# A change to a kernel

A Trainium2 kernel in raw Bass for eight cores. Each change is traced through the code before it is run; then its result is given, and at the end why.

## The inputs

From the reference program:

~~~python
kernel_name = 'mk_flamingo_gated_d2_seqx_r4_c130c2'
~~~

The reference program's inputs, by name, type and shape, before any split over the cores:

~~~text
x: float32 [2, 512, 256]
ctx_1024: float32 [2, 1024, 256]
fside_1x1xSxS2_0: float32 [1, 1, 512, 1024]
mask_BxSxS2_bf1: bool [2, 512, 1024]
g_xattn: float32 [2]
g_ffn: float32 [2]
L0_xattn_wq: float32 [256, 256]
L0_xattn_bq: float32 [256]
L0_xattn_wk: float32 [256, 256]
L0_xattn_bk: float32 [256]
L0_xattn_wv: float32 [256, 256]
L0_xattn_bv: float32 [256]
L0_xattn_wo: float32 [256, 256]
L0_xattn_bo: float32 [256]
L0_ffn_ternary_weight: int32 [256, 256]
L0_ffn_bias: float32 [256]
L0_ffn_act_scale: float32 []
L1_xattn_Wq: float32 [1024, 256]
L1_xattn_Wk: float32 [1024, 256]
L1_xattn_Wv: float32 [1024, 256]
L1_xattn_Wp: float32 [256, 1024]
L1_ffn_gate_w: float32 [1024, 256]
L1_ffn_up_w: float32 [1024, 256]
L1_ffn_down_w: float32 [256, 1024]
L1_ffn_s_in: float32 [1]
L1_ffn_s_in_down: float32 [1]
~~~

## The kernel

This version passes the check below. Parts that the changes do not touch are left out, as marked.

~~~python
from contextlib import ExitStack
import concourse.bass as bass
from concourse import mybir
ALU = mybir.AluOpType
ACT = mybir.ActivationFunctionType
AX = mybir.AxisListType
F32 = mybir.dt.float32
F32R = mybir.dt.float32r
BF16 = mybir.dt.bfloat16
FP8 = mybir.dt.float8e4
U8 = mybir.dt.uint8
U32 = mybir.dt.uint32
I32 = mybir.dt.int32
RMAX = bass.bass_isa.ReduceOp.max
P = 128
CORES = 8
B, SQ, SK, D = 2, 512, 1024, 256
QTILES = SQ // P
DC = D // P
KC = SK // P
HEADS = 16
DIM0, DIM1 = 16, 64
PAIRS = HEADS // 2
FF = 1024
BLK = 16
# ... lines 26 to 39 left out
SUB = 512
# ... lines 41 to 47 left out
L0 = Layer("l0", 4, 32, (range(0, 2), range(2, 4), range(4, 6), range(6, 8)))
L1 = Layer("l1", 2, 64, (range(0, 4), range(4, 8)))
FILL = [[] for _ in range(HEADS)]
TURNS = 6
GU_TURNS = 4
FILL[0].append(("V", 0, 3))
for _tp in range(4):
    FILL[2 + _tp].append(("V", 1, _tp))
    FILL[6 + _tp].append(("V", 2, _tp))
    FILL[10 + _tp].append(("V", 3, _tp))
for _p in range(3, PAIRS):
    for _half in range(2):
        FILL[2 * (_p - 3) + _half + 1].append(("K", _p, _half))
IN_PS_O = {("V", 0, 1), ("V", 0, 3), ("K", 3, 0)}
BESIDE_KEYS = {unit for units in FILL for unit in units if unit[0] == "V" and len(units) > 1}
# ... lines 63 to 76 stand in the diff
LATE = [[unit for unit in units if unit[0] == "K"] for units in FILL]
for _t in (1,):
    MIDST[_t], LATE[_t] = LATE[_t], MIDST[_t]
# ... lines 80 to 87 stand in the diff
    loads = dict(x=x, ctxT=ctxT, mask=mask, fside=fside, cols=cols, wq0=wq0, wk0=wk0, wv0=wv0, wo0=wo0,
                 w_tern=w_tern, wq1=wq1, wk1=wk1, wv1=wv1, wp1=wp1, ident=ident)
    with ExitStack() as st:
        T = {}
        def sb(name, shape, dt=F32, stack=st):
            T[name] = stack.enter_context(nc.sbuf_tensor("t_" + name, shape, dt))
            return T[name]
        sb("ident", [P, P])
        ident_bf = sb("ident_bf", [P, P], BF16)
        x_sb = sb("x", [P, D])
        xn = sb("xn", [P, D])
        xnT = sb("xnT", [P, DC, P])
        sb("rows", [P, sum(n for _, n in ROWS)])
        sb("cols", [P, sum(n for _, n in COLS)])
        part_of = {}
        for tile, parts in (("rows", ROWS), ("cols", COLS)):
# ... lines 104 to 107 left out
        s_both = T["rows"][:, 5:7]
        tg, s_act, s_in_, s_down, bo_sb, bf_sb = (part_of[n] for n, _ in ROWS)
        bk_sb, bq_sb, side_sb, bv_sb = (part_of[n] for n, _ in COLS)
# ... lines 111 to 130 left out
        with ExitStack() as here:
            ctx = sb("ctxT", [P, DC, SK], stack=here)
        ctx_lo = sb("ctx_lo", [P, DC, SK], F32R)
        probs = sb("probs", [P, NB, SK])
        with ExitStack() as here:
            wk1_sb = sb("wk1", [P, DC, HEADS * DIM1], stack=here)
            wv1_sb = sb("wv1", [P, DC, HEADS * DIM1], stack=here)
# ... lines 138 to 144 left out
        fside_sb = sb("fside", [P, SK])
        with ExitStack() as here:
# ... lines 147 to 150 left out
            wq0_sb = sb("wq0", [P, DC, D], stack=here)
            with ExitStack() as inner:
                wk0_sb = sb("wk0", [P, DC, D], stack=inner)
# ... lines 154 to 162 left out
        with ExitStack() as here:
            wq1_sb = sb("wq1", [P, DC, HEADS * DIM1], stack=here)
        pt1 = sb("pt1", [P, 2, L1.side, KC, P])
        with ExitStack() as here:
            pt0 = sb("pt0", [P, 2, L0.side, KC, P], stack=here)
            k0 = sb("k0", [P, PAIRS, SK // 2], F32R, here)
# ... lines 169 to 173 left out
            with ExitStack() as inner:
                wv0_sb = sb("wv0", [P, DC, D], stack=inner)
            wv0_lo = sb("wv0_lo", [P, DC, D], F32R, here)
            wo0_sb = sb("wo0", [P, L0.groups, D], stack=here)
            mask_u8 = sb("mask", [P, SK], U8, here)
# ... lines 179 to 202 left out
        ps_s = st.enter_context(nc.psum_tensor("ps_s", [P, 2, SK], F32))
        ps_t = st.enter_context(nc.psum_tensor("ps_t", [P, 2, 512], F32))
        ps_o = st.enter_context(nc.psum_tensor("ps_o", [P, 512], F32))
        ps_j = st.enter_context(nc.psum_tensor("ps_j", [P, 512], F32))
        def sem(name):
            return st.enter_context(nc.semaphore(name))
        G = {n: sem("s_" + n) for n in (
            "warm", "clock", "q0tokens", "q0four", "wk0part", "wv0hi", "wv0lo", "maskbias", "zeroed", "identbf", "tanh", "var", "sd", "xn", "xnT", "dve",
            "k0", "k0hi", "k0lo", "q0", "q0raw", "q0hi", "q0scaled", "q0lo", "v0act", "v0dve",
            "y0", "res0", "turn_rec", "xint", "turn_int", "xintT", "ff0", "turn_x",
            "k1", "k1hi", "k1lo", "parthi", "parthi1", "ctxlo", "part", "q1", "q1hi", "q1lo", "j", "v1out",
# ... lines 214 to 220 stand in the diff
            for L in (L0, L1)}
        block = st.enter_context(nc.Block())
        def blocks(v):
            return v.rearrange("p (b e) -> p b e", e=BLK)
        def spread(v, n):
            return v.unsqueeze(2).to_broadcast([P, n // BLK, BLK])
        def part_tiles(i):
            name, c, half = PARTS[i]
            cols = slice(half * 512, (half + 1) * 512)
            return [v[:, c, cols] for v in {"ctx": (ctx, ctx_hi, ctx_lo), "wk1": (wk1_sb, wk1_hi, wk1_lo),
                                            "wv1": (wv1_sb, wv1_hi, wv1_lo)}[name]]
        def keys_bank0(c, half):
            return ps_s[:, 0, half * 512:(half + 1) * 512] if c == 0 else (ps_o, ps_j)[half][:, :]
# ... lines 234 to 244 left out
        def turn_bank(L, t, half):
            if L is L1 or t < OWN_BANKS:
                return ps_t[:, half, :], (t - 1, half)
            i = 2 * (t - OWN_BANKS) + half
            bank = (ps_t[:, 0, :], ps_t[:, 1, :], ps_j[:, :])[i % 3]
            if i >= 3:
                return bank, (OWN_BANKS + (i - 3) // 2, (i - 3) % 2)
            return bank, (OWN_BANKS - 1, i) if i < 2 else None
# ... lines 253 to 264 left out
        banks = {"j": ps_j[:, :], "o": ps_o[:, :], "t": ps_t[:, 0, :], "s0": ps_s[:, 1, 0:512], "s1": ps_s[:, 1, 512:1024]}
        def early_bank(p, half):
            return ps_s[:, p, half * 512:(half + 1) * 512] if p < 2 else (ps_j, ps_o)[half][:, :]
        def bank_of(L, unit):
            if unit[0] == "W":
                return ("j", "s0", "s1", "o", "o", "j")[unit[1]]
            if L is L0:
                return "jo"[unit[2] % 2]
            if unit in BESIDE_KEYS:
                return "t"
            return "o" if unit in IN_PS_O else "j"
        @block.sync
# ... lines 277 to 289 stand in the diff
                        for part, (src, made) in enumerate(((k0_hi, "k0hi"), (k0_lo, "k0lo"))):
                            sp.wait_ge(G[made], 2 * c + half + 1)
                            at = 2 * w * half + w * part
                            sp.dma_start(k0[at:at + w, p, :].bitcast(F32),
# ... lines 294 to 303 stand in the diff
                sp.dma_start(w_raw[:, m, :], w_ff[:, m, :]).then_inc(LD[name], 16)
            sp.wait_ge(G["k1hi"], 2 * PAIRS)
            load("wp1")
            sp.wait_ge(G["final"], 1)
            sp.dma_start(out, x_sb[:, :]).then_inc(G["out"], 16)
            sp.wait_ge(G["out"], 16)
        @block.gpsimd
        def _(pool):
            pool.memset(clock[:, :], 1.0).then_inc(G["clock"], 1)
            pool.memset(warm[:, :], 1.0).then_inc(G["warm"], 1)
            pool.memset(v0[:, :, :, :], 0.0).then_inc(G["zeroed"], 1)
            pool.wait_ge(LD["ident"], 16)
            pool.tensor_scalar(ident_bf[:, :], T["ident"][:, :], 1.0, 0.0, ALU.mult, ALU.add
# ... lines 317 to 325 stand in the diff
                if i == 6:
# ... lines 327 to 351 stand in the diff
            pool.wait_ge(G["part"], 2)
            for h in range(2):
                pool.wait_ge(G["q0hi"], 3 + h)
                if h:
                    pool.wait_ge(G["q0lo"], 3)
                hi, lo = (q[:, h, 4:8, :].rearrange("p n q -> p (n q)") for q in (q0_hi, q0_lo))
                pool.tensor_scalar(scaled, q0_raw[:, 512:1024], side_sb[:, h:h + 1], 0.0, ALU.mult, ALU.add
                                   ).then_inc(G["q0scaled"], 1)
                pool.wait_ge(G["q0scaled"], h + 1)
                pool.tensor_tensor(lo, scaled, hi.bitcast(F32), ALU.subtract).then_inc(G["q0lo"], 1)
            pool.wait_ge(G["q0lo"], 4)
            def spread_reciprocals(L, g):
# ... lines 364 to 367 left out
                elif L is L1:
# ... lines 369 to 373 left out
            for g in range(L0.groups):
                for i in SPLIT[g]:
                    split(i)
                spread_reciprocals(L0, g)
            for i in SPLIT[L0.groups]:
                split(i)
# ... lines 380 to 406 left out
        def _(pe):
            def second_keys0(half):
                keys, bank, name = slice(half * 512, (half + 1) * 512), keys_bank0(1, half), "oj"[half]
                free(name)
                former[name] = G["k0lo"], 3 + half
                terms = [(w[:, c, :], k[:, c, keys]) for w, k in (
                    (wk0_hi, ctx_hi), (wk0_lo[:, :, P:D], ctx_hi), (wk0_hi, ctx_lo)) for c in range(DC)]
                pe.wait_ge(G["parthi1" if half else "parthi"], 2)
                for n, (w, k) in enumerate(terms):
                    if n == 2 * DC:
                        context_split(half)
                    mm = pe.matmul(bank, w, k, start=(n == 0), stop=(n == len(terms) - 1))
                mm.then_inc(G["k0"], 1)
            def context_split(half):
                pe.wait_ge(*((G["part"], 2) if half else (G["ctxlo"], 2)))
            def project_values0(tp):
# ... lines 423 to 425 left out
                for i in range(2):
                    keys = slice((2 * tp + i) * P, (2 * tp + i + 1) * P)
                    terms = [(k[:, c, keys], w[:, c, :]) for c in range(DC)
                             for k, w in ((ctx_hi, wv0_hi), (ctx_hi, wv0_lo), (ctx_lo, wv0_hi))]
                    for n, (k, w) in enumerate(terms):
                        mm = pe.matmul(bank[:, i * D:(i + 1) * D], k, w, start=(n == 0),
                                       stop=(n == len(terms) - 1))
                return mm
            def project_keys1(p, half, bank, cols=slice(0, 512)):
                pe.wait_ge(G["part"], 4 if p < PAIRS // 2 else 8)
                keys = slice(half * 512 + cols.start, half * 512 + cols.stop)
                terms = [(w[:, c, p * P:(p + 1) * P], k[:, c, keys]) for c in range(DC)
                         for w, k in ((wk1_hi, ctx_hi), (wk1_hi, ctx_lo), (wk1_lo, ctx_hi))]
                for n, (w, k) in enumerate(terms):
                    mm = pe.matmul(bank[:, cols], w, k, start=(n == 0), stop=(n == len(terms) - 1))
                return mm
            def project_values1(quad, tp, bank, tiles=range(2)):
                pe.wait_ge(G["part"], 6 if quad < 2 else 10)
                cols = slice(quad * D, (quad + 1) * D)
                for i in tiles:
                    keys = slice((2 * tp + i) * P, (2 * tp + i + 1) * P)
                    terms = [(k[:, c, keys], w[:, c, cols]) for c in range(DC)
                             for k, w in ((ctx_hi, wv1_hi), (ctx_hi, wv1_lo), (ctx_lo, wv1_hi))]
                    for n, (k, w) in enumerate(terms):
                        mm = pe.matmul(bank[:, i * D:(i + 1) * D], k, w, start=(n == 0),
                                       stop=(n == len(terms) - 1))
                return mm
            def turn(bank, pieces, eye):
                for i, piece in enumerate(pieces):
                    mm = pe.transpose(bank[:, i * P:(i + 1) * P], piece, eye)
                return mm
# ... lines 457 to 462 left out
            def fill(L, unit):
                kind, n, part = unit
                name = bank_of(L, unit)
                bank = banks[name]
                free(name)
                if L is L0:
                    mm = project_values0(part)
                    former[name] = (G["v0act"], part + 1) if part < 3 else (G["v0dve"], part - 2)
                elif kind == "K":
                    mm = project_keys1(n, part, bank)
                    former[name] = G["k1lo"], 2 * n + part + 1
                elif kind == "W":
                    mm = turned_weights(n, bank)
                    former[name] = G["wturned"], n + 1
                else:
                    mm = project_values1(n, part, bank)
                    former[name] = G["v1out"], 4 * n + part + 1
                mm.then_inc(G["j"], 1)
            def scores0(t):
# ... lines 482 to 488 left out
                for part, q in enumerate((q0_hi, q0_lo)):
                    for half in range(2):
                        rows = slice(half * P // 2, (half + 1) * P // 2)
                        mm = pe.matmul(ps_s[:, t % 2, half * 512:(half + 1) * 512], q[rows, h, p, :], k0[rows, p, :],
                                       start=(part == 0), stop=(part == 1))
                mm.then_inc(s["scores"], 1)
            def scores1(p):
# ... lines 496 to 501 left out
                for half in range(2):
                    cols = slice(half * 512, (half + 1) * 512)
                    for i, (q, k) in enumerate(terms):
                        for h in range(2):
                            rows = slice(h * DIM1, (h + 1) * DIM1)
                            mm = pe.matmul(ps_s[:, h, cols], q[rows, p, :], k[rows, slot, cols], start=(i == 0),
                                           stop=(i == len(terms) - 1))
                mm.then_inc(s["scores"], 1)
            def turn_probs(L, t):
                s = S[L.name]
                pe.wait_ge(s["exp"], t + 1)
                for half in range(2):
# ... lines 514 to 516 left out
                    elif t == 0:
                        pe.wait_ge(G["q1lo"], half + 1)
                    elif before:
# ... lines 520 to 526 left out
            def weigh_values(L, g, chunks):
# ... lines 528 to 530 left out
                if chunks and chunks[0] == 0:
# ... lines 532 to 534 left out
                    elif g and not own:
                        pe.wait_ge(s["attn"], g)
                    elif L is L1:
# ... lines 538 to 546 left out
                for c in chunks or ():
                    for j in range(L.side):
# ... lines 549 to 553 left out
                        mm = pe.matmul(weighed[j * w:(j + 1) * w, :], values, pt[:, g % 2, j, c, :],
                                       start=(c == 0), stop=(c == KC - 1), skip_group_check=True)
                if chunks and chunks[-1] == KC - 1:
                    if not own:
                        pe.wait_ge(s["spread"], g + 1)
                        mm = pe.transpose(divisors, rec_wide[:, g % 2, :], T["ident"][:, :])
                    mm.then_inc(s["pv"], 1)
            def attention0(meanwhile):
                for t in range(3):
                    scores0(t)
                    meanwhile(t)
                for t in range(HEADS):
# ... lines 566 to 573 stand in the diff
            def attention1(meanwhile):
                scores1(0)
                meanwhile()
                for t in range(HEADS):
                    if t % 2 == 0 and t // 2 + 1 < PAIRS:
                        scores1(t // 2 + 1)
                    turn_probs(L1, t)
                    if t < L1.side:
                        for unit in FILL[t]:
                            fill(L1, unit)
                    else:
                        weigh_values(L1, t // L1.side - 1, L1.chunks[t % L1.side])
                        for unit in MIDST[t] + LATE[t]:
                            if bank_of(L1, unit) == "t":
# ... lines 588 to 600 stand in the diff
                turn(ps_t[:, half, :], columns(of), T["ident"][:, :]).then_inc(G["q0"], 1)
            def raise_clock(n, bank=ps_t[:, 1, 0:P]):
                for _ in range(n):
                    pe.matmul(bank, clock[:, :], clock[:, :], start=True, stop=True)
            pe.wait_ge(G["clock"], 1)
            raise_clock(CLOCK[0])
# ... lines 607 to 635 stand in the diff
                project_out0(g)
            project_out0(L0.groups - 1).then_inc(G["y0"], 1)
            def early_keys(p, halves=range(2), parts=range(2)):
                for half in halves:
                    if len(parts) == 2:
                        mm = project_keys1(p, half, early_bank(p, half))
                    else:
                        at, = parts
                        mm = project_keys1(p, half, early_bank(p, half), slice(256 * at, 256 * at + 256))
                    if parts[-1] == 1:
                        mm.then_inc(G["k1"], 1)
            def early_values(tp, tiles):
                name = bank_of(L1, ("V", 0, tp))
# ... lines 649 to 651 left out
                mm = project_values1(0, tp, banks[name], tiles)
                if tiles[-1] == 1:
                    mm.then_inc(G["j"], 1)
# ... lines 655 to 666 left out
            for c in range(DC):
                mm = pe.matmul(ps_t[:, 1, 0:D], x_intT[:, c, :], tern[:, c, :], start=(c == 0), stop=(c == DC - 1))
            mm.then_inc(G["ff0"], 1)
# ... lines 670 to 676 left out
            pe.wait_ge(LD["wq1"], 16)
            pe.wait_ge(G["xnT"], 2)
            for n in range(2):
                for i in range(4):
                    for c in range(DC):
                        at = (4 * n + i) * P
                        mm = pe.matmul(ps_t[:, n, i * P:(i + 1) * P], wq1_sb[:, c, at:at + P], xnT[:, c, :],
                                       start=(c == 0), stop=(c == DC - 1))
                mm.then_inc(G["q1"], 1)
# ... lines 686 to 701 left out
            def project_out(g):
                pe.wait_ge(S["l1"]["attn"], g + 1)
                return pe.matmul(ps_s[:, 0, 0:D], attn[:, g, :], wp1_sb[:, g, :], start=(g == 0),
# ... lines 705 to 707 left out
            pe.wait_ge(LD["wp1"], 16)
# ... lines 709 to 712 left out
            for i in range(GU_TURNS):
                fill(L1, ("W", i, 0))
            pe.wait_ge(G["centred"], 1)
            raise_clock(CLOCK[1])
# ... lines 717 to 720 left out
            for half in range(2):
                for j in range(2):
                    for c in range(DC):
                        mm = pe.matmul(ps_s[:, j, half * 512:(half + 1) * 512], xqT[:, c, :],
                                       guT[:, j, c, half * 512:(half + 1) * 512], start=(c == 0),
                                       stop=(c == DC - 1))
                    mm.then_inc(G["gu"], 1)
            for i in range(GU_TURNS, TURNS):
                fill(L1, ("W", i, 0))
            all_copied(pe, L1, HEADS - 1)
            pe.wait_ge(G["hid"], 2)
            raise_clock(CLOCK[2])
            pe.wait_ge(G["hscale"], 1)
            raise_clock(CLOCK[3])
            pe.wait_ge(G["wturned"], TURNS)
            raise_clock(TCLOCK[0])
            for half in range(2):
                cols = slice(DOWN_AT[half], DOWN_AT[half + 1])
                pe.wait_ge(G["hq%d" % half], 1)
                turn(ps_t[:, half, :].bitcast(BF16), columns(hq[:, cols]), ident_bf[:, :]).then_inc(G["turn_h"], 1)
                raise_clock(TCLOCK[1], ps_s[:, 0, 0:P])
                pe.wait_ge(G["hT%d" % half], 1)
                for c in range(cols.start // P, cols.stop // P):
                    mm = pe.matmul(ps_o[:, 0:D], hT[:, c, :], dnT[:, c, :], start=(c == 0), stop=(c == FF // P - 1))
            mm.then_inc(G["down"], 1)
        @block.scalar
        def _(act):
# ... lines 748 to 757 left out
            def copy_turned(L, t):
# ... lines 759 to 761 left out
                for half in range(2):
                    if copier(L, t, half) == "dve":
                        continue
                    chunks = slice(half * KC // 2, (half + 1) * KC // 2)
# ... lines 766 to 772 left out
            def high_keys0(c, half):
                act.wait_ge(G["k0"], 2 * c + half + 1)
                keys = slice(half * 512, (half + 1) * 512)
                act.activation(k0_hi[:, c, keys], keys_bank0(c, half), ACT.Identity, bias=bk_sb[:, c:c + 1]
                               ).then_inc(G["k0hi"], 1)
            def high_queries0(half):
                act.wait_ge(G["q0raw"], half + 1)
                for h in range(2):
                    act.activation(q0_hi[:, h, 4 * half:4 * half + 4, :].rearrange("p n q -> p (n q)"),
                                   q0_raw[:, half * 512:(half + 1) * 512], ACT.Copy, scale=side_sb[:, h:h + 1]
                                   ).then_inc(G["q0hi"], 1)
            def take_values0(tp):
                act.wait_ge(G["j"], tp + 1)
                if tp == 0:
                    act.wait_ge(G["zeroed"], 1)
                act.activation(v0[:, 2 * tp:2 * tp + 2, :, 0:DIM0].rearrange("p c h d -> p (c h) d"),
# ... lines 789 to 795 stand in the diff
                pairs = ps_j[:, half * P:(half + 1) * P].rearrange("p (n d) -> p n d", n=4)
                act.activation(q0_four[:, 4 * half:4 * half + 4, :, :],
                               pairs.unsqueeze(2).to_broadcast([P, 4, 4, 2 * DIM0]), ACT.Copy).then_inc(G["q0four"], 1)
            act.wait_ge(G["warm"], 1)
            load_table(ACT.Sqrt)
            act.dma_start(T["ident"][:, :], ident).then_inc(LD["ident"], 16)
            act.dma_start(T["cols"][:, :], loads["cols"]).then_inc(LD["cols"], 16)
            deviation()
            load_table(ACT.Exp)
# ... lines 805 to 831 stand in the diff
            load_table(ACT.Sqrt)
            def high_keys1(p, half, bank):
                if p >= K1_SLOTS:
                    act.wait_ge(S["l1"]["scores"], p - K1_SLOTS + 1)
                act.activation(k1_half(k1_hi, p, half), bank, ACT.Copy).then_inc(G["k1hi"], 1)
            def take_early(p, halves=range(2)):
                for half in halves:
                    act.wait_ge(G["k1"], 2 * p + half + 1)
                    high_keys1(p, half, early_bank(p, half))
            taken = [SK // (2 * P)]
            def take(unit):
                kind, n, part = unit
                bank = banks[bank_of(L1, unit)]
                taken[0] += 1
                act.wait_ge(G["j"], taken[0])
                if kind == "K":
                    high_keys1(n, part, bank)
                elif kind == "W":
# ... lines 850 to 854 left out
                else:
                    if n >= 2:
                        act.wait_ge(S["l1"]["pv"], 2 * (n - 2) + 2)
                    act.activation(v1[:, n % 2, 2 * part:2 * part + 2, :].rearrange("p c n -> p (c n)"),
# ... lines 859 to 863 left out
            take(("V", 0, 0))
# ... lines 865 to 867 left out
            take(("V", 0, 1))
# ... lines 869 to 890 left out
            take(("V", 0, 2))
            for t in range(HEADS):
                for unit in LATE[t - 1] if t else []:
                    take(unit)
# ... lines 895 to 899 left out
                for unit in MIDST[t]:
                    take(unit)
# ... lines 902 to 909 left out
            for half in range(2):
                cols = slice(half * 512, (half + 1) * 512)
                act.wait_ge(G["gu"], 2 * half + 1)
                act.activation(sig[:, cols], ps_s[:, 0, cols], ACT.Silu, scale=gsc[:, 3, 0:1]).then_inc(G["silu"], 1)
            for i in range(GU_TURNS, TURNS):
                take(("W", i, 0))
            for half in range(2):
                cols = slice(DOWN_AT[half], DOWN_AT[half + 1])
                act.wait_ge(G["clamped"], half + 1)
                act.activation(power[:, cols], over[:, cols], ACT.Square, scale=SQUARE ** 0.5).then_inc(G["square"], 1)
# ... lines 920 to 924 left out
        def _(dve):
# ... lines 926 to 934 left out
            def done(n):
                dve.wait_ge(G["dve"], n)
            lns = [0]
            def layernorm(centred=None):
# ... lines 939 to 953 left out
                dve.tensor_scalar(xn[:, :], x_sb[:, :], mv[:, 0:1], rs, ALU.subtract, ALU.mult
                                  ).then_inc(G["xn"], 1)
            def maxima(L, t):
# ... lines 957 to 960 left out
                dve.tensor_tensor_reduce(out=probs[:, t % NB, :], in0=ps_s[:, t % 2, :],
# ... lines 962 to 985 left out
                    dve.wait_ge(s["pv"], g + 1)
                then(dve.tensor_copy(attn[:, g, :], divisors))
                if L is L0 and g == L0.groups - 1:
                    meanwhile0()
                    dve.wait_ge(s["pv"], g + 1)
                ins = dve.tensor_tensor(attn[:, g, :], weighed, attn[:, g, :], ALU.mult)
                if L is L0:
                    then(ins)
                    ins = dve.tensor_scalar(attn[:, g, :], attn[:, g, :], bv_sb[:, g:g + 1], None, ALU.add)
                ins.then_inc(s["attn"], 1)
# ... lines 996 to 1003 stand in the diff
                    if t + 3 < HEADS:
                        maxima(L0, t + 3)
                    copy_turned0(t)
                    reciprocals0(t)
                    between0(t)
                take_weighed(L0, L0.groups - 2)
                take_weighed(L0, L0.groups - 1)
            def attention1():
                for t in range(2):
                    maxima(L1, t)
# ... lines 1014 to 1026 left out
            def raw_queries0(half):
                dve.wait_ge(G["q0"], half + 1)
                pairs = slice(4 * half, 4 * half + 4)
                dve.tensor_tensor(q0_raw[:, half * 512:(half + 1) * 512].rearrange("p (n q) -> p n q", q=P),
                                  ps_t[:, half, :].rearrange("p (n q) -> p n q", q=P),
                                  bq_sb[:, pairs].unsqueeze(2).to_broadcast([P, 4, P]), ALU.add
                                  ).then_inc(G["q0raw"], 1)
            def low_queries0(h):
                dve.wait_ge(G["q0hi"], h + 1)
                hi, lo = (q[:, h, 0:4, :].rearrange("p n q -> p (n q)") for q in (q0_hi, q0_lo))
                dve.scalar_tensor_tensor(out=lo, in0=q0_raw[:, 0:512], scalar=side_sb[:, h:h + 1],
                                         in1=hi.bitcast(F32), op0=ALU.mult, op1=ALU.subtract
                                         ).then_inc(G["q0lo"], 1)
            def take_values0(tp):
                dve.wait_ge(G["j"], tp + 1)
                dve.tensor_copy(v0[:, 2 * tp:2 * tp + 2, :, 0:DIM0].rearrange("p c h d -> p (c h) d"),
                                values_bank0(tp).rearrange("p (n d) -> p n d", d=DIM0)).then_inc(G["v0dve"], 1)
            def low_keys0(c, half):
                dve.wait_ge(G["k0hi"], 2 * c + half + 1)
                keys = slice(half * 512, (half + 1) * 512)
                dve.scalar_tensor_tensor(out=k0_lo[:, c, keys], in0=keys_bank0(c, half), scalar=bk_sb[:, c:c + 1],
                                         in1=k0_hi[:, c, keys].bitcast(F32), op0=ALU.add, op1=ALU.subtract
                                         ).then_inc(G["k0lo"], 1)
            def low_keys1(p, half, bank):
                dve.wait_ge(G["k1hi"], 2 * p + half + 1)
                dve.tensor_tensor(k1_half(k1_lo, p, half), bank, k1_half(k1_hi, p, half).bitcast(F32), ALU.subtract
# ... lines 1053 to 1056 left out
            def largest(m, half):
                dve.wait_ge(LD[("gate", "up", "down")[m]], 16)
# ... lines 1059 to 1064 left out
            def residual0():
                for name in ("rows", "w_tern"):
                    dve.wait_ge(LD[name], 16)
# ... lines 1068 to 1071 left out
                                              op0=ALU.mult, op1=ALU.add))
            def scales0():
                then(dve.tensor_scalar(sc[:, 8:9], s_act, 1e-5, None, ALU.max))
                then(dve.reciprocal(sc[:, 9:10], sc[:, 8:9]))
                dve.tensor_scalar(sc[:, 12:13], sc[:, 8:9], 3.0e38, None, ALU.min)
                dve.memset(sc[:, 10:12], 0.0)
                then(dve.tensor_tensor(not_nan[:, :], s_act, s_act, ALU.is_equal))
                dve.copy_predicated(sc[:, 10:11], not_nan[:, :], sc[:, 12:13])
                then(dve.copy_predicated(sc[:, 11:12], not_nan[:, :], sc[:, 9:10]))
            def gates0():
# ... lines 1082 to 1089 stand in the diff
            dve.wait_ge(LD["x"], 16)
            layernorm()
            dve.wait_ge(LD["wk0"], 16)
            dve.tensor_copy(wk0_hi[:, :, :], wk0_sb[:, :, P:D]).then_inc(G["wk0part"], 1)
            dve.wait_ge(G["wk0part"], 1)
# ... lines 1095 to 1111 stand in the diff
            attention0()
            largest(0, 1)
            dve.wait_ge(G["y0"], 1)
            dve.scalar_tensor_tensor(out=x_sb[:, :], in0=ps_j[:, 0:D], scalar=tg[:, 0:1], in1=x_sb[:, :],
                                     op0=ALU.mult, op1=ALU.add).then_inc(G["res0"], 1)
            dve.wait_ge(G["res0"], 1)
            layernorm()
            dve.wait_ge(G["xn"], 2)
            then(dve.tensor_scalar(rnd[:, :], xn[:, :], sc[:, 11:12], QB, ALU.mult, ALU.min))
            then(dve.tensor_scalar(rnd[:, :], rnd[:, :], -QB, ROUND, ALU.max, ALU.add))
            dve.tensor_scalar(x_int[:, :], rnd[:, :], -ROUND, None, ALU.add).then_inc(G["xint"], 1)
# ... lines 1123 to 1129 left out
            def low_queries1(n):
                dve.wait_ge(G["q1hi"], n + 1)
                dve.scalar_tensor_tensor(out=q1_four(q1_lo, n), in0=ps_t[:, n, :], scalar=D ** -0.5,
                                         in1=q1_four(q1_hi, n).bitcast(F32), op0=ALU.mult, op1=ALU.subtract
                                         ).then_inc(G["q1lo"], 1)
            scale_parts = [wblk[:, k, :, :].rearrange("p m b -> p (m b)") for k in range(4)]
            def weight_scales(step):
                _, r1, scale, _ = scale_parts
                low8, least8, high8 = [wblk8[:, k, :] for k in range(3)]
                if step == 1:
                    e4m3_scale(r1, high8, least8)
                    e4m3_low(r1, low8)
                    for m in range(NMAT):
                        of = slice(m * NBLK, (m + 1) * NBLK)
# ... lines 1144 to 1179 left out
            def off_grid(a, square, out):
                return dve.scalar_tensor_tensor(out=out, in0=square, scalar=GRID, in1=a, op0=ALU.add, op1=ALU.subtract)
# ... lines 1182 to 1186 left out
            def weights_to_grid(i):
                m, j = divmod(i, MCOLS // SUB)
                cols = slice(j * SUB, (j + 1) * SUB)
                w, q = w_raw[:, m, cols], w_fp4[:, m, cols]
# ... lines 1191 to 1213 left out
            dve.wait_ge(LD["fside"], 16)
            attention1()
            dve.wait_ge(G["y1"], 1)
            then(dve.scalar_tensor_tensor(out=x_sb[:, :], in0=ps_s[:, 0, 0:D], scalar=tg[:, 1:2], in1=x_sb[:, :],
                                          op0=ALU.mult, op1=ALU.add))
            r0 = blk[:, 0, 0:D // BLK]
            def centre():
                then(dve.tensor_scalar(xn[:, :], x_sb[:, :], mv[:, 0:1], None, ALU.subtract))
# ... lines 1222 to 1227 left out
            def inverse_scales(n, sixth, unscaled):
                r0, r1, _, _, least, inverse = (blk[:, k, 0:n // BLK] for k in range(6))
                _, least8, high8 = (blk8[:, k, 0:n // BLK] for k in range(3))
# ... lines 1231 to 1235 left out
            def block_scales(n):
                _, r1, scale = (blk[:, k, 0:n // BLK] for k in range(3))
                low8, _, high8 = (blk8[:, k, 0:n // BLK] for k in range(3))
# ... lines 1239 to 1247 left out
            done(over_scaled)
# ... lines 1249 to 1251 left out
            halves = slice(0, 512), slice(512, FF)
            def half_blocks(k, half):
                return blk[:, k, half * 512 // BLK:(half + 1) * 512 // BLK]
            for half, cols in enumerate(halves):
                dve.wait_ge(G["gu"], 2 * half + 2)
                dve.wait_ge(G["silu"], half + 1)
                dve.scalar_tensor_tensor(out=hid[:, cols], in0=ps_s[:, 1, cols], scalar=gsc[:, 3, 1:2],
                                         in1=sig[:, cols], op0=ALU.mult, op1=ALU.mult).then_inc(G["hid"], 1)
                dve.wait_ge(G["hid"], half + 1)
                largest_hid = mark(dve.tensor_reduce(half_blocks(0, half), blocks(hid[:, cols]), AX.X, ALU.max,
                                                     apply_absolute_value=True))
            done(largest_hid)
            inverse_scales(FF, sc[:, 4:5], sc[:, 6:7])
            dve.sem_inc(G["hscale"], 1)
            for half in range(2):
                cols = slice(DOWN_AT[half], DOWN_AT[half + 1])
                then(dve.tensor_tensor(blocks(over[:, cols]), blocks(hid[:, cols]),
                                       spread(blk[:, 5, cols.start // BLK:cols.stop // BLK], cols.stop - cols.start),
                                       ALU.mult))
                clamp(over[:, cols]).then_inc(G["clamped"], 1)
            block_scales(FF)
            for half in range(2):
                cols = slice(DOWN_AT[half], DOWN_AT[half + 1])
                dve.wait_ge(G["square"], half + 1)
                then(add_grid(over[:, cols], power[:, cols]))
                then(off_grid(over[:, cols], power[:, cols], grid[:, cols]))
                dve.tensor_tensor(blocks(hq[:, cols]), blocks(grid[:, cols]),
                                  spread(blk[:, 2, cols.start // BLK:cols.stop // BLK], cols.stop - cols.start),
# ... lines 1280 to 1284 left out
            dve.wait_ge(G["down"], 1)
            dve.scalar_tensor_tensor(out=x_sb[:, :], in0=ps_o[:, 0:D], scalar=sc[:, 13:14], in1=x_sb[:, :],
                                     op0=ALU.mult, op1=ALU.add).then_inc(G["final"], 1)
def kernel(**inputs):
# ... lines 1289 to 1308 left out
    shared = {
        "rows": np.concatenate([one_row[n] for n, _ in ROWS]),
        "cols": np.concatenate([by_column[n] for n, _ in COLS], 1),
        "wq0": turned(v["L0_xattn_wq"]), "wk0": turned(v["L0_xattn_wk"]), "wv0": turned(v["L0_xattn_wv"]),
        "wo0": by_partition(wo.reshape(HEADS * L0.width, D)),
        "w_tern": turned(v["L0_ffn_ternary_weight"]),
        "wq1": turned(v["L1_xattn_Wq"]), "wk1": turned(v["L1_xattn_Wk"]), "wv1": turned(v["L1_xattn_Wv"]),
        "wp1": turned(v["L1_xattn_Wp"]),
        "w_ff": np.stack([by_partition(v["L1_ffn_" + n + "_w"]).reshape(P, MCOLS) for n in ("gate", "up", "down")], 1),
        "ident": np.eye(P, dtype=np.float32),
    }
    mask = v["mask_BxSxS2_bf1"].view(np.uint8)
    maps = []
    for core in range(CORES):
        b, tile = divmod(core, QTILES)
        rows = slice(tile * P, (tile + 1) * P)
        own_inputs = {"x": v["x"][b, rows], "ctxT": turned(v["ctx_1024"][b]), "mask": mask[b, rows],
                      "fside": v["fside_1x1xSxS2_0"][0, 0, rows]}
# ... lines 1327 to 1334 left out
~~~

## The check

Each version is built for the chip and then run in the instruction-level simulator with its race detector on. The run must end, and the outputs must be finite and agree with the reference within bounds. A version can fail by a data race, a semaphore race, a deadlock, NaN or inf, wrong values, a read of memory that it has not written, or a refusal by the build. The simulator fills memory that was never written with NaN and refuses most reads of bytes that still belong to an earlier tile. The race detector takes semaphore waits and drains, with what follows from them, as order. Queue order serves between TensorE's matmuls and transposes, except in the row-tile case below; on another engine it does not order a compute instruction's write after an earlier compute instruction's read, whatever the distance. It also counts as data races, when nothing orders them, two engines on one PSUM bank and 32-partition quadrant, reads included; two matmuls from different row tiles of one tiling mode into one bank and quadrant; and two Pool instructions in which different Q7 cores both read or both write the same 16 partitions, the cores being counted from each operand's start partition. A wait on an engine's compute instruction covers its earlier compute instructions. Most reads of SBUF or PSUM bytes last written under another tensor's name are refused, padding included.

## Change 1, to the kernel above

~~~diff
--- before.py
+++ after.py
@@ -63,14 +63,13 @@
 PARTS = [("ctx", c, half) for half in range(2) for c in range(DC)]
 for _half in range(2):
     PARTS += [(m, c, _half) for m in ("wk1", "wv1") for c in range(DC)]
-SPLIT = (range(0), range(4, 6), range(6, 8), range(0), range(8, 12))
+SPLIT = (range(4, 6), range(6, 8), range(8, 10), range(10, 12), range(0))
 QUANT = [[] for _ in range(HEADS)]
 for _i in range(NSUB):
     QUANT[2 + _i].append(_i)
 STEPS = [() for _ in range(HEADS)]
 STEPS[2:6] = (0,), (1, 2), (3,), (4,)
 STEPS[11] = (5,)
-FILL0 = [[("V", 0, 2)], [("V", 0, 3)]] + [[] for _ in range(HEADS - 2)]
 BETWEEN0 = (13, 14, 15)
 TANH0 = 6
 MIDST = [[unit for unit in units if unit[0] == "V"] for units in FILL]
@@ -80,8 +79,9 @@
 ROWS = [("gates", 4), ("act_scale", 1), ("s_in", 1), ("s_in_down", 1), ("bo0", D), ("b_ffn", D)]
 COLS = [("bk0", DC), ("bq0", PAIRS), ("side0", 2), ("bv0", L0.groups)]
 ACT_COPIES = 3
-OWN_BANKS = 3
-CLOCK = (40, 72, 30, 60, 55)
+OWN_BANKS = 2
+CLOCK = (40, 72, 30, 60)
+FRONT_CLOCK = (8, 14, 14)
 TCLOCK = (16, 8)
 DOWN_AT = (0, 640, FF)
 def build(nc, x, ctxT, mask, fside, rows, cols, wq0, wk0, wv0, wo0, w_tern, wq1, wk1, wv1, wp1, w_ff, ident, out):
@@ -214,7 +214,7 @@
             "wblkmax", "gmax", "wscale", "wover", "wsquare", "wgrid", "wfp4",
             "y1", "wturned", "centred", "xq", "turn_xq", "xqT", "gu", "silu", "hid", "hscale", "clamped", "square", "hq0", "hq1", "turn_h", "hT0", "hT1", "down",
             "final", "out")}
-        LD = {n: sem("ld_" + n) for n in [*loads, "rows", "gate", "up", "down"]}
+        LD = {n: sem("ld_" + n) for n in [*loads, "rows", "ctxT0", "ctxT1", "gate", "up", "down"]}
         K0S = [sem("k0_pair%d" % p) for p in range(PAIRS)]
         S = {L.name: {n: sem(f"{L.name}_{n}") for n in (
             "scores", "max", "exp", "rec", "norm", "spread", "turn0", "turn1", "copyact", "copydve", "pv", "attn")}
@@ -277,13 +277,18 @@
         def _(sp):
             def load(name):
                 sp.dma_start(T[name][tuple([slice(None)] * len(T[name].shape))], loads[name]).then_inc(LD[name], 16)
-            for name in ("x", "wk0", "ctxT", "wq0", "wv0", "mask"):
+            for name in ("x", "wq0", "wk0"):
+                load(name)
+            for c in range(DC):
+                sp.dma_start(ctx[:, c, :], ctxT[:, c, :]).then_inc(LD["ctxT%d" % c], 16)
+            for name in ("wv0", "mask"):
                 load(name)
             w = 2 * DIM0
             for c in range(DC):
                 if c:
                     sp.dma_start(T["rows"][:, :], rows.partition_broadcast(P)).then_inc(LD["rows"], 16)
                     load("w_tern")
+                    load("wk1")
                 for i in range(P // w):
                     p = c * (P // w) + i
                     for half in range(2):
@@ -294,10 +299,10 @@
                                          src[i * w:(i + 1) * w, c, half * 512:(half + 1) * 512].bitcast(F32)
                                          ).then_inc(K0S[p], 16)
             load("wo0")
-            load("wk1")
+            load("wv1")
             for p in range(PAIRS):
                 sp.wait_ge(K0S[p], 64)
-            for name in ("wq1", "wv1", "fside"):
+            for name in ("wq1", "fside"):
                 load(name)
             sp.wait_ge(S["l0"]["scores"], HEADS)
             for m, name in enumerate(("gate", "up", "down")):
@@ -317,9 +322,7 @@
                                ).then_inc(G["identbf"], 1)
             def split(i):
                 raw, hi, lo = part_tiles(i)
-                if i < 4:
-                    pool.wait_ge(G["k0"], PARTS[i][2] + 1)
-                elif i == 4:
+                if i == 4:
                     pool.wait_ge(G["j"], KC // 2)
                     pool.wait_ge(G["q0lo"], 4)
                     pool.wait_ge(LD["wk1"], 16)
@@ -327,25 +330,29 @@
                     pool.wait_ge(LD["wv1"], 16)
                 if i >= 4:
                     pool.tensor_scalar(hi, raw, 1.0, 0.0, ALU.mult, ALU.add).then_inc(G["parthi"], 1)
-                if i < 4:
-                    pool.wait_ge(G["parthi1"], i - 1)
-                else:
-                    pool.wait_ge(G["parthi"], i - 1)
+                pool.wait_ge(G["parthi"], i - 1)
                 pool.tensor_tensor(lo, raw, hi.bitcast(F32), ALU.subtract).then_inc(G["part"], 1)
-            pool.wait_ge(LD["ctxT"], 16)
+            def low_context(i, done):
+                raw, hi, lo = part_tiles(i)
+                _, c, half = PARTS[i]
+                pool.wait_ge(G["k0"], half + 1)
+                pool.wait_ge(*((G["parthi1"], c + 1) if half else (G["parthi"], c + 1)))
+                pool.tensor_tensor(lo, raw, hi.bitcast(F32), ALU.subtract).then_inc(G[done], 1)
             for i in (2, 3):
                 raw, hi, _ = part_tiles(i)
+                pool.wait_ge(LD["ctxT%d" % PARTS[i][1]], 16)
                 pool.tensor_scalar(hi, raw, 1.0, 0.0, ALU.mult, ALU.add).then_inc(G["parthi1"], 1)
+            low_context(1, "ctxlo")
             pool.wait_ge(LD["wv0"], 16)
             pool.tensor_scalar(wv0_hi[:, :, :], wv0_sb[:, :, :], 1.0, 0.0, ALU.mult, ALU.add).then_inc(G["wv0hi"], 1)
             pool.wait_ge(G["wv0hi"], 1)
             pool.tensor_tensor(wv0_lo[:, :, :], wv0_sb[:, :, :], wv0_hi[:, :, :].bitcast(F32), ALU.subtract
                                ).then_inc(G["wv0lo"], 1)
-            split(2)
+            low_context(2, "part")
             pool.wait_ge(LD["mask"], 16)
             pool.tensor_scalar(mask_bias[:, :], mask_u8[:, :], -MASKED, MASKED, ALU.mult, ALU.add
                                ).then_inc(G["maskbias"], 1)
-            split(3)
+            low_context(3, "part")
             scaled = q0_raw[:, 0:512]
             pool.wait_ge(LD["cols"], 16)
             pool.wait_ge(G["q0lo"], 2)
@@ -566,8 +573,8 @@
                     if t + 3 < HEADS:
                         scores0(t + 3)
                     turn_probs(L0, t)
-                    for unit in FILL0[t]:
-                        fill(L0, unit)
+                    if t == 0:
+                        second_keys0(1)
                     if t >= L0.side:
                         weigh_values(L0, t // L0.side - 1, L0.chunks[t % L0.side])
                 weigh_values(L0, L0.groups - 1, range(KC))
@@ -588,13 +595,15 @@
                                 former["t"] = copied(L1, t, 0)
                             fill(L1, unit)
                 weigh_values(L1, L1.groups - 1, range(KC))
-            def first_keys0(half):
-                keys = slice(half * 512, (half + 1) * 512)
-                pe.wait_ge(LD["ctxT"], 16)
+            def first_keys0():
                 for c in range(DC):
-                    mm = pe.matmul(ps_s[:, 0, keys], wk0_sb[:, c, 0:P], ctx[:, c, keys], start=(c == 0),
-                                   stop=(c == DC - 1))
-                mm.then_inc(G["k0"], 1)
+                    pe.wait_ge(LD["ctxT%d" % c], 16)
+                    for half in range(2):
+                        keys = slice(half * 512, (half + 1) * 512)
+                        mm = pe.matmul(ps_s[:, 0, keys], wk0_sb[:, c, 0:P], ctx[:, c, keys], start=(c == 0),
+                                       stop=(c == DC - 1))
+                        if c == DC - 1:
+                            mm.then_inc(G["k0"], 1)
             def turn_queries0(half):
                 pe.wait_ge(G["q0four"], half + 1)
                 of = q0_four[:, 4 * half:4 * half + 4, :, :].rearrange("p n r d -> p (n r d)")
@@ -607,29 +616,29 @@
             pe.wait_ge(LD["ident"], 16)
             pe.wait_ge(G["xn"], 1)
             turn(ps_o, columns(xn), T["ident"][:, :]).then_inc(G["turn_x"], 1)
-            raise_clock(CLOCK[4])
-            pe.wait_ge(LD["wk0"], 16)
-            first_keys0(0)
+            raise_clock(FRONT_CLOCK[0], ps_s[:, 1, 0:P])
             pe.wait_ge(LD["wq0"], 16)
             pe.wait_ge(G["xnT"], 1)
             for c in range(DC):
                 mm = pe.matmul(ps_j[:, 0:D], xnT[:, c, :], wq0_sb[:, c, :], start=(c == 0), stop=(c == DC - 1))
             mm.then_inc(G["q0tokens"], 1)
-            first_keys0(1)
+            raise_clock(FRONT_CLOCK[1], ps_s[:, 1, 0:P])
             for half in range(2):
                 turn_queries0(half)
+            raise_clock(FRONT_CLOCK[2], ps_s[:, 1, 0:P])
+            pe.wait_ge(LD["wk0"], 16)
+            first_keys0()
             pe.wait_ge(G["wk0part"], 2)
             second_keys0(0)
             fill(L0, ("V", 0, 0))
+            fill(L0, ("V", 0, 1))
             def project_out0(g):
                 pe.wait_ge(S["l0"]["attn"], g + 1)
                 return pe.matmul(ps_j[:, 0:D], attn[:, g, :], wo0_sb[:, g, :], start=(g == 0),
                                  stop=(g == L0.groups - 1))
             def meanwhile0(t):
-                if t == 0:
-                    second_keys0(1)
-                if t == 1:
-                    fill(L0, ("V", 0, 1))
+                if t < 2:
+                    fill(L0, ("V", 0, t + 2))
             attention0(meanwhile0)
             pe.wait_ge(LD["wo0"], 16)
             for g in range(L0.groups - 1):
@@ -789,7 +798,7 @@
                                values_bank0(tp).rearrange("p (n d) -> p n d", d=DIM0), ACT.Copy).then_inc(G["v0act"], 1)
             def high_part(i):
                 raw, hi, _ = part_tiles(i)
-                act.wait_ge(LD["ctxT"], 16)
+                act.wait_ge(LD["ctxT%d" % PARTS[i][1]], 16)
                 act.activation(hi, raw, ACT.Copy).then_inc(G["parthi"], 1)
             def copy_queries0(half):
                 act.wait_ge(G["q0tokens"], 1)
@@ -805,27 +814,27 @@
             act.wait_ge(G["turn_x"], 1)
             act.activation(xnT[:, :, :].rearrange("p c q -> p (c q)"), ps_o[:, 0:D], ACT.Copy
                            ).then_inc(G["xnT"], 1)
-            for i in range(2):
-                high_part(i)
-            act.wait_ge(LD["cols"], 16)
-            high_keys0(0, 0)
             copy_queries0(0)
             copy_queries0(1)
-            high_keys0(0, 1)
+            act.wait_ge(LD["cols"], 16)
+            high_part(0)
             high_queries0(0)
+            high_part(1)
+            for half in range(2):
+                high_keys0(0, half)
             high_keys0(1, 0)
             take_values0(0)
             high_queries0(1)
+            take_values0(1)
             exponentials(L0, 0)
-            high_keys0(1, 1)
-            take_values0(1)
+            take_values0(2)
             exponentials(L0, 1)
             for t in range(HEADS):
                 if t + 2 < HEADS:
                     exponentials(L0, t + 2)
                 copy_turned(L0, t)
                 if t == 0:
-                    take_values0(2)
+                    high_keys0(1, 1)
                 if t == TANH0:
                     act.wait_ge(LD["rows"], 16)
                     act.activation(tg[:, :], tg[:, :], ACT.Tanh).then_inc(G["tanh"], 1)
@@ -996,8 +1005,6 @@
             def attention0():
                 for t in range(3):
                     maxima(L0, t)
-                    if t < 2:
-                        low_keys0(1, t)
                 for t in range(HEADS):
                     if t % L0.side == 0 and t >= 2 * L0.side:
                         take_weighed(L0, t // L0.side - 2)
@@ -1082,8 +1089,10 @@
                 then(dve.tensor_scalar(sc[:, 10:11], sc[:, 10:11], tg[:, 2:3], None, ALU.mult))
                 then(dve.tensor_scalar(bf_sb[:, :], bf_sb[:, :], tg[:, 2:3], None, ALU.mult))
             def between0(t):
+                if t == 0:
+                    take_values0(3)
                 if t == 1:
-                    take_values0(3)
+                    low_keys0(1, 1)
                 if t in BETWEEN0:
                     (residual0, scales0, gates0)[BETWEEN0.index(t)]()
             dve.memset(eps[:, :], EPS)
@@ -1095,17 +1104,17 @@
             dve.tensor_tensor(wk0_lo[:, :, P:D], wk0_sb[:, :, P:D], wk0_hi[:, :, :].bitcast(F32), ALU.subtract
                               ).then_inc(G["wk0part"], 1)
             dve.wait_ge(LD["cols"], 16)
+            for half in range(2):
+                raw_queries0(half)
+            for h in range(2):
+                low_queries0(h)
+            raw, hi, lo = part_tiles(0)
             dve.wait_ge(G["k0"], 1)
-            for i in range(DC):
-                raw, hi, lo = part_tiles(i)
-                dve.wait_ge(G["parthi"], i + 1)
-                dve.tensor_tensor(lo, raw, hi.bitcast(F32), ALU.subtract).then_inc(G["ctxlo"], 1)
-            low_keys0(0, 0)
-            raw_queries0(0)
-            low_keys0(0, 1)
-            low_queries0(0)
-            low_queries0(1)
-            raw_queries0(1)
+            dve.wait_ge(G["parthi"], 1)
+            dve.tensor_tensor(lo, raw, hi.bitcast(F32), ALU.subtract).then_inc(G["ctxlo"], 1)
+            for half in range(2):
+                low_keys0(0, half)
+            low_keys0(1, 0)
             dve.wait_ge(G["maskbias"], 1)
             def meanwhile0():
                 largest(0, 0)
~~~

### Trace

1. Hunks in order.
- `SPLIT` moves parts 4–11 one or more groups earlier and drops `FILL0`.
- `OWN_BANKS` goes from 3 to 2. `CLOCK` loses an entry and `FRONT_CLOCK` is new.
- `LD` gains `ctxT0` and `ctxT1`.
- SP: loads are reordered, ctx is split by `c`, and wk1 and wv1 load earlier.
- Pool: `split` loses its i<4 branch and `low_context` covers parts 1, 2, 3.
- PE attention: `second_keys0(1)` moves to t=0 and the V fills move before it.
- PE front: `first_keys0` handles both halves, clock matmuls go to `ps_s[:, 1, 0:P]`, and queries come first.
- ACT and DVE: front order changed; `high_keys0(1, 1)`, `low_keys0(1, 1)` and `take_values0` moved.

2. ctx loads. `sp.dma_start(ctx[:, c, :], ctxT[:, c, :])` increments its own semaphore by 16, one DMA per semaphore. Does any wait still name the old `LD["ctxT"]`, which nothing now increments? The printed users were `first_keys0`, `high_part` and the Pool start, and all three now name `ctxT%d` with the chunk they read. `PARTS` is (c0,h0), (c1,h0), (c0,h1), (c1,h1), so `PARTS[i][1]` is the chunk. No printed wait is orphaned.

3. `ctx_lo` is allocated after ctx's stack is closed, so it is treated as lying on ctx's bytes. Can a low write overtake a reader of raw ctx? PE emits c0h0, c0h1, c1h0 (k0=1), c1h1 (k0=2). The Trainium skill (TensorE page) says matmuls complete in program order, so k0≥1 covers both chunks of half 0 and k0≥2 those of half 1.
- Part 0, DVE: waits `k0` 1 and `parthi` 1.
- Part 1, Pool: `k0` 1, `parthi` 2, so ACT's `high_part(1)` is done.
- Part 2: `k0` 2, `parthi1` 1. Part 3: `k0` 2, `parthi1` 2.

The two `parthi1` increments come from Pool itself, in order. Every raw reader is covered.

4. Counts. `ctxlo` gets one from DVE and one from Pool; `context_split(0)` waits for the full 2, so neither increment can stand in for the other. `part` gets 1 and 2 from `low_context`, then splits 4–11 raise it to 10, matching the waits 4, 6, 8, 10. `parthi` holds ACT's two before split(4), whose wait i-1=3 needs Pool's own. The last, i=11, waits for 10 and gets 2+8. These agree.

5. PSUM at the front. `first_keys0` opens two groups interleaved, `start` in `ps_s[:,0,0:512]` and `ps_s[:,0,512:1024]`. Does one start clear the other's bits? Each half is 512 fp32, one 2 KiB bank, and the PSUM page's zero region is one bank, so they are independent. The `FRONT_CLOCK` matmuls write `ps_s[:,1,0:128]`, a third bank with no reader before `scores0(1)`. `high_keys0(0,1)` on ACT and `low_keys0(0,0)` on DVE read different banks, and same-half reads are chained by `k0hi`.

6. Query order. PE waits `xnT` and `wq0`, makes q tokens in ps_j, then `turn_queries0` waits `q0four` from ACT. ACT copies both before it waits for `cols`; the copy uses no bias. DVE `raw_queries0` follows its own `cols` wait. `low_queries0(0)` and `low_queries0(1)` need `q0hi` 1 and 2, both from `high_queries0(0)`, which needs `q0raw` 1. Only then does ACT run `high_part(1)`, and DVE its low part. No cycle here: nothing in the query path up to `low_queries0(1)` needs keys.

7. Banks o and j through `former`:
- `second_keys0(0)` in o leaves (`k0lo`,3).
- V0 in j leaves (`v0act`,1); PE already waited `q0four` 2.
- V1 in o waits `k0lo` 3 and leaves (`v0act`,2).
- V2 in j waits `v0act` 1 and leaves (`v0act`,3).
- V3 in o waits `v0act` 2 and leaves (`v0dve`,1).
- `second_keys0(1)` in j waits `v0act` 3 and leaves (`k0lo`,4).

ACT takes values 0, 1, 2 with j=1, 2, 3; DVE takes 3 with j=4. Counts match.

8. Is there a deadlock across these? ACT: `high_keys0(1,0)`, values 0, high queries, values 1, exp 0, values 2, exp 1. V1 needs `k0lo` 3, which needs `k0hi` 3, already issued. PE: scores 0, V2, scores 1, V3, scores 2, so exp 0 precedes V2's consumer without needing it. At t=0 PE runs scores 3, turn 0, `second_keys0(1)`. ACT runs exp 2, copies turn 0, then `high_keys0(1,1)` on k0=4. DVE at t=0 takes V3 after copying turn 0; at t=1 it runs maxima(4), copies turn 1, then `low_keys0(1,1)` on `k0hi` 4. PE at t=1 issues scores 4 first.

9. Keys for c=1 come later; who needs them? SP waits `k0hi` and `k0lo` 4 for pairs 4–7. The chunk holds 128 of 256 columns, eight heads of 16, so pairs 4–7 serve heads 8–15 in natural order; the line setting `p` in `scores0` is left out. Scores 8 is issued at PE t=5, well after DVE t=1. SP issues rows, w_tern and wk1 before the c=1 waits, and wv1 after all k0 DMAs; Pool's split(4) and split(6) waits are reachable.

10. `OWN_BANKS=2`: t=0,1 use ps_t. t=2 gives i=0,1 with before (1,0), (1,1). t=3 half 0 is i=2, ps_j, `None`; half 1 is i=3, ps_t 0, before (2,0). t=15 gives i=26, 27, before (13,1), (14,0). For ps_j at t=3 the last use is `second_keys0(1)`, released at `k0lo` 4. The `None` branch falls in left-out lines; `former["j"]` carries the right pair if it calls `free`. `k0lo` 4 comes at DVE t=1, before turn 3 is needed, so such a wait would not hang.

11. Value terms. `project_values0` reads `ctx_lo` of half 1 for tp 2 and 3, now before `second_keys0(1)` waits for `part` 2. The waits at its head are left out; `context_split(half)` exists as a separate helper that covers this.

12. Pool split(4) waits `j` 4, which in the old order also followed `second_keys0(1)`; it no longer does. Does that matter? It does if the bytes of `wk1_hi` are also those of `wk0_hi` or `wk0_lo`. Their allocations are left out, so no printed line shows a clash. Earlier wk1 and wv1 loads have the same unseen dependence on address sharing; their printed consumers wait `LD["wk1"]` and `LD["wv1"]`.

13. `q0_raw[:, 0:512]` overwritten by Pool: `q0lo` 2 covers DVE's readers and `q0hi` 3 covers ACT's half 0 reads. Removed `CLOCK[4]` has no other printed user.

14. Weighing: no printed line shows a fault. Counts, banks and engine orders close. The riskiest new access is Pool's `low_context` write over raw ctx, closed by `pool.wait_ge(G["k0"], half + 1)` with its `parthi` wait. The remaining doubt is unseen: address sharing at split(4), and the wait before ps_j at turn 3. Were either wrong, a data race would be met first. The forecast is a pass.

Verdict before the run: it passes the check (chance of passing: 66 in 100).

### Result

The version failed with a data race.

~~~text
RaceCondition: Single-core race (core 0)
WRITE(t_wk1_hi) without proper synchronization with prior op READ(t_wk0_hi) which is PE instruction #175, but this WRITE is only synchronized with PE instructions through #154.
Prior Instruction I-516 :  PE Matmult wait:S[s_part]>=2 out=[dt.float32@ps_j_set:[[512, 128], [1, 512]]] in=[dt.float32r@t_ctx_lo_set+512:[[2048, 128], [1, 512]], dt.float32r@t_wk0_hi_set:[[256, 128], [1, 128]]] start_tensor_calc=False stop_tensor_calc=False tile_size=(128, 128) tile_position=(0, 0) 
Current Instruction I-192 :  PL TensorScalarPtr out=[dt.float32r@t_wk1_hi_set+1024:[[2048, 128], [1, 512]]] in=[dt.float32@t_wk1_set+1024:[[2048, 128], [1, 512]], 1, 0] op0=AluOpType.mult reverse0=False op1=AluOpType.add reverse1=False apply_transpose=False is_tensor_scalar_addr=False is_scalar_tensor_tensor=False is_tensor_tensor_scan=False negate_second_output=False  update:S[s_parthi]++1
~~~

## Why change 1 failed

Another version passed the same check. Against the failing version:

~~~diff
--- before.py
+++ after.py
@@ -324,6 +324,7 @@
                 raw, hi, lo = part_tiles(i)
                 if i == 4:
                     pool.wait_ge(G["j"], KC // 2)
+                    pool.wait_ge(G["k0"], 2 * DC)
                     pool.wait_ge(G["q0lo"], 4)
                     pool.wait_ge(LD["wk1"], 16)
                 if i == 6:
~~~

Pool's `split(5)`, which runs straight after `split(4)`, writes `wk1_hi` with `pool.tensor_scalar(hi, raw, 1.0, 0.0, ...)` while PE may still be reading `wk0_hi` in `second_keys0(1)`. The message shows that the two names share bytes: matmul I-516 reads `t_wk0_hi` into `ps_j`, and I-192 writes `t_wk1_hi` from element 1024, which is chunk 1 of half 0 and so `PARTS[5]`.

In `split(4)`, and so before `split(5)`, Pool waits `pool.wait_ge(G["j"], KC // 2)`, that is 4 value fills. In the old order `second_keys0(1)` ran in `meanwhile0(0)`, ahead of the fills of tp 1, 2 and 3, so `j` at 4 also covered its matmuls, since PE matmuls complete in program order. The change issues all four fills first and moves `second_keys0(1)` to `if t == 0:` in the head loop. `j` now reaches 4 before those reads. The new `SPLIT` also puts both calls ahead of `spread_reciprocals(L0, 0)`; its waits are left out, so the printed lines do not tell whether the old place would have ordered the write. The other waits (`q0lo`, `LD["wk1"]`, `parthi`) say nothing about them either; the message's sync point, PE #154 against reader #175, agrees.

The repair's `pool.wait_ge(G["k0"], 2 * DC)` waits for the fourth `k0` increment, which sits on the last matmul of `second_keys0(1)`. That orders the write after every `wk0_hi` read: a cure, not a silencing. A chip could be harmed: the overview page says engines synchronise only through semaphores, and weights overwritten before PE reads them would give wrong layer-0 keys (not run).

The trace in hindsight. Step 12 went wrong. It noticed that `j` 4 "also followed `second_keys0(1)`; it no longer does", asked whether the bytes of `wk1_hi` are those of `wk0_hi`, and closed with "no printed line shows a clash". It assumed no sharing because the allocations are left out. The printed `elif i == 4:` wait hints otherwise: `split(4)` reads only `wk1`, yet waits for value fills and `q0lo` 4. Its operands do not need those waits, so they probably protect earlier users of the bytes, though they do not say which tensor; and the kernel reuses space through nested stacks throughout, `wk0_sb` among them. `second_keys0` reads `wk0_hi` in four of its six terms. Step 14 named "address sharing at split(4)" and a data race as the remaining doubt, yet forecast a pass. It also called Pool's `low_context` write the riskiest new access, which was wrong: the access that failed was the `wk1_hi` write. Step 12 did not weigh that `SPLIT`, listed in step 1, also moves that write ahead of `spread_reciprocals(L0, 0)`.

Step 10's other doubt, the wait before `ps_j` at turn 3, was not reported, and the passing version leaves it untouched. Step 9's mapping of pairs to heads stays unproved but did not matter.

To carry over. When a change moves instructions past the increment that another engine waits on, list every read that this count used to cover and check that some wait still covers it. A wait on work unrelated to the operands hints at shared bytes.
